# A change to a kernel

A Trainium2 kernel in raw Bass. Each change is traced through the code before it is run; then its result is given, and at the end why.

## The inputs

From the reference program:

~~~python
kernel_name = 'mk_prb_d1_jaxref_r4_b4c94a'
~~~

The reference program's inputs, by name, type and shape:

~~~text
L0_attn_x: float32 [4, 2048, 256]
L0_attn_Wq: float32 [256, 256]
L0_attn_bq: float32 [256]
L0_attn_Wk: float32 [256, 256]
L0_attn_bk: float32 [256]
L0_attn_Wv: float32 [256, 256]
L0_attn_bv: float32 [256]
L0_attn_Wp: float32 [256, 256]
L0_attn_bp: float32 [256]
L0_attn_bias_table: float32 [499, 16]
L0_attn_temperature: float32 [1]
L0_ffn_w1: float32 [1024, 256]
L0_ffn_b1: float32 [1024]
L0_ffn_w2: float32 [256, 1024]
L0_ffn_b2: float32 [256]
~~~

## The kernel

This version passes the check below. Parts that the changes do not touch are left out, as marked.

~~~python
from contextlib import ExitStack
import concourse.bass as bass
from concourse import mybir
ALU = mybir.AluOpType
ACT = mybir.ActivationFunctionType
AX = mybir.AxisListType
F32 = mybir.dt.float32
BF16 = mybir.dt.bfloat16
F16 = mybir.dt.float16
P = 128
BATCH, TOKENS, EMB = 4, 2048, 256
HEADS = 16
HDIM = EMB // HEADS
HIDDEN = 1024
TABLE = 499
EPS = 1e-5
KT = EMB // P
HT = HIDDEN // P
CHUNK = 512
TPC = CHUNK // P
CHUNKS = BATCH * TOKENS // CHUNK
CPB = TOKENS // CHUNK
NHEAD = BATCH * HEADS
QT = TOKENS // P
PARTS = 3
PAIRS = 6
SROWS = PAIRS * HDIM
MROWS = SROWS + PARTS
SLOTS = 3
VCOLS = 32
STEPS = QT
HALVES = 2
AHEAD = 4
FIRST_KEY = TOKENS - CHUNK
ORDER = "0m1m2v3"
WWIDE = CHUNK + 3 * P
REV = CHUNK + P - 2
DELTA = 1024
ITEMS = 2 * KT
LOW = 2.0 ** 11
X_SLOTS = 3
MADE = [("q", 0), ("q", 1), ("v", 0), ("v", 1), ("k", 0), ("k", 1)]
SPLIT = [i for i, (what, _) in enumerate(MADE) if what != "v"]
TURN_BANKS = (0, 1, 2)
ATT_BANK = 3
MAX_BANKS = (4, 6)
ALL_CHUNKS = QT * CPB
ALL_UNITS = QT * HALVES
ATT_STEP, PEAK_STEP = 3, STEPS - AHEAD + 2
ATT_AT, PEAK_AT = CPB * (ATT_STEP - 1), CPB * (PEAK_STEP - 1)
def place_of(chunk):
    return chunk + (chunk >= ATT_AT) + (chunk >= PEAK_AT)
ATT_PLACE, PEAK_PLACE, FIRST_PEAK_PLACE = ATT_AT, PEAK_AT + 1, -1 - CPB
CHUNK_AT = {place_of(c): c for c in range(-CPB, ALL_CHUNKS)}
def bank_at(place):
    return TURN_BANKS[place % 3]
def high_half(x):
    v = x.bitcast(BF16)
    return v[(slice(None),) * (len(v.shape) - 1) + (slice(1, None, 2),)]
def at_least(engine, sem, value):
    if isinstance(value, int) and value <= 0:
        return
    engine.wait_ge(sem, value)
def build(nc, x, wq, bq, wk, bk, wv, bv, wp, bp, table, temperature, w1, b1, w2, b2, out):
    with ExitStack() as ctx:
        def sb(name, shape, dt=F32):
            return ctx.enter_context(nc.sbuf_tensor(name, shape, dt))
        def sem(name):
            return ctx.enter_context(nc.semaphore(name))
        parts_dram = nc.dram_tensor("parts_dram", [2, PARTS, BATCH * EMB, TOKENS], BF16).ap()
        base_dram = nc.dram_tensor("base_dram", [BATCH * TOKENS, EMB], F32).ap()
        delta_dram = nc.dram_tensor("delta_dram", [2, HEADS, DELTA], F32).ap()
# ... lines 73 to 110 left out
        q_stack = stack_room[:, 0]
        k_stack = stack_room[:, 1]
# ... lines 113 to 132 left out
        delta = room[0:HEADS, DELTA:2 * DELTA]
        delta_rev = room[0:HEADS, 2 * DELTA:3 * DELTA]
# ... lines 135 to 139 left out
        ps = ctx.enter_context(nc.psum_tensor("ps", [P, 8, CHUNK], F32))
# ... lines 141 to 149 left out
        sign_turned = sem("sign_turned")
# ... lines 151 to 154 left out
        delta_ok = sem("delta_ok")
        delta_stored = sem("delta_stored")
# ... lines 157 to 161 left out
        xt_turned = sem("xt_turned")
# ... lines 163 to 170 left out
        h_taken = sem("h_taken")
        y_ready = sem("y_ready")
        y_taken = [sem("y_taken0"), sem("y_taken1")]
# ... lines 174 to 180 left out
        base_stored = sem("base_stored")
        part_stored = [sem("part_stored0"), sem("part_stored1")]
        stack_loaded = sem("stack_loaded")
        bias_max_loaded = sem("bias_max_loaded")
        bias_exp_loaded = sem("bias_exp_loaded")
        ones_ok = sem("ones_ok")
        unit_ready = sem("unit_ready")
        unit_done = sem("unit_done")
# ... lines 189 to 213 left out
        PROJ_LOADS, LOADS = 7, 7
        AHEAD_OF_TURNS = 6
        SIGN_GROUPS = HT * KT // TPC
        block = ctx.enter_context(nc.Block())
        @block.sync
        def _(sp):
            def row(v):
                return bass.AP(tensor=v.tensor, offset=v.offset, ap=[[0, P], [1, v.shape[0]]])
            def weight(w):
                return w.rearrange("(t p) c -> p t c", p=P)
# ... lines 224 to 226 left out
            sp.dma_start(bq_col[:, :], bq.rearrange("(t p) -> p t", p=P),
                         allow_slow_non_contiguous=True).then_inc(proj_loaded, 16)
            sp.dma_start(bk_col[:, :], bk.rearrange("(t p) -> p t", p=P),
                         allow_slow_non_contiguous=True).then_inc(proj_loaded, 16)
            sp.dma_start(bv_row[:, :], row(bv)).then_inc(proj_loaded, 16)
            sp.dma_start(wv_sb[:], weight(wv)).then_inc(proj_loaded, 16)
            sp.dma_start(wk_sb[:], weight(wk)).then_inc(proj_loaded, 16)
            sp.dma_start(w_raw[0].rearrange("p (t c) -> p t c", t=HT), w1.rearrange("(t p) c -> p t c", p=P)).then_inc(w1_loaded, 16)
            sp.dma_start(table_in[:, 0:3], table[0:3 * P, :].rearrange("(t p) h -> p t h", p=P)).then_inc(w_loaded, 16)
            sp.dma_start(table_in[0:TABLE - 3 * P, 3], table[3 * P:TABLE, :]).then_inc(w_loaded, 16)
            sp.dma_start(b1_col[:, :], b1.rearrange("(t p) -> p t", p=P),
                         allow_slow_non_contiguous=True).then_inc(w_loaded, 16)
            sp.dma_start(b2_row[:, :], row(b2)).then_inc(w_loaded, 16)
            sp.dma_start(bp_row[:, :], row(bp)).then_inc(w_loaded, 16)
            sp.dma_start(w_raw[1].rearrange("p (t c) -> p t c", t=KT), w2.rearrange("(t p) c -> p t c", p=P)).then_inc(w_loaded, 16)
            sp.dma_start(wproj[:], weight(wp)).then_inc(w_loaded, 16)
            def load_x(c):
                sp.wait_ge(x_loaded, 16 * c)
                sp.dma_start(x_in[:, bass.ds(c % X_SLOTS, 1)], x_rows[:, bass.ds(c, 1)]).then_inc(x_loaded, 16)
            def store_parts(c):
                rows = (c // CPB) * EMB
                cols = (c % CPB) * CHUNK
                for i in range(ITEMS):
                    sp.wait_ge(split_ok, ITEMS * c + i + 1)
                    dst = parts_dram[i // KT, :, bass.ds(rows + (i % KT) * P, P), bass.ds(cols, CHUNK)]
                    sp.dma_start(dst.rearrange("a r c -> r a c"), qk_part[:, i % 2]).then_inc(part_stored[i % 2], 16)
            def store_base(c):
                sp.wait_ge(base_ok, c + 1)
                sp.dma_start(base_rows[:, bass.ds(c, 1)], base[:]).then_inc(base_stored, 16)
            load_x(1)
            load_x(2)
            store_parts(0)
            store_parts(1)
            sp.wait_ge(delta_ok, 1)
            sp.dma_start(delta_dram[0], delta).then_inc(delta_stored, 16)
            sp.dma_start(delta_dram[1], delta_rev).then_inc(delta_stored, 16)
            store_base(0)
            load_x(3)
            with sp.Fori(2, CHUNKS - 2) as c:
                store_parts(c)
                store_base(c - 1)
                load_x(c + 2)
            for c in range(CHUNKS - 2, CHUNKS):
                store_parts(c)
                store_base(c - 1)
            store_base(CHUNKS - 1)
            for i in range(2):
                sp.wait_ge(part_stored[i], 16 * 2 * CHUNKS)
            sp.wait_ge(base_stored, 16 * CHUNKS)
            sp.wait_ge(delta_stored, 2 * 16)
            def load_stack(n):
                slot = n % SLOTS
                at_least(sp, stack_loaded, 16 * 12 * n)
                at = 0
                for a in range(PARTS):
                    k = PARTS - a
                    for j in range(k):
                        sp.dma_start(q_stack[at + j * HDIM:at + (j + 1) * HDIM, bass.ds(slot, 1), :],
                                     parts_dram[0, a, bass.ds(n * HDIM, HDIM), :]).then_inc(stack_loaded, 16)
                    for j in range(k):
                        sp.dma_start(k_stack[at + j * HDIM:at + (j + 1) * HDIM, bass.ds(slot, 1), :],
                                     parts_dram[1, j, bass.ds(n * HDIM, HDIM), :]).then_inc(stack_loaded, 16)
                    at += k * HDIM
            def toeplitz(which, n, width):
                r = delta_dram[which, bass.ds(n % HEADS, 1), 0:width]
                return bass.AP(tensor=r.tensor, offset=r.offset, ap=[[1, P], [1, width]])
            def load_bias_max(n):
                if not isinstance(n, int) or n > 0:
                    sp.wait_ge(unit_done, ALL_UNITS * (n - 1) + 4 * HALVES)
                sp.dma_start(bias_max[:, :], toeplitz(0, n, WWIDE)).then_inc(bias_max_loaded, 16)
            def load_bias_exp(n):
                at_least(sp, scores_biased, 4 * n)
                sp.dma_start(bias_exp[:, :], toeplitz(1, n, CHUNK)).then_inc(bias_exp_loaded, 16)
            def load_peak(n):
                sp.wait_ge(peak_copied, n + 1)
                dst = q_stack[SROWS:MROWS, bass.ds(n % SLOTS, 1), :].rearrange("a s (t p) -> a (s t) p", p=P)
                sp.dma_start(dst, peak_rows[:, :]).then_inc(peak_loaded, 16)
            load_stack(0)
            load_bias_max(0)
            load_stack(1)
            load_bias_max(1)
            load_peak(0)
            def head_loads(n, stack=True, peaks_too=True):
                if stack:
                    at_least(sp, scores_ready, ALL_CHUNKS * n)
                    load_stack(n + 2)
                load_bias_exp(n)
                if stack:
                    load_bias_max(n + 2)
                if peaks_too:
                    load_peak(n + 1)
            head_loads(0)
            with sp.Fori(1, NHEAD - 2) as n:
                head_loads(n)
            head_loads(NHEAD - 2, stack=False)
            head_loads(NHEAD - 1, stack=False, peaks_too=False)
            def load_base(g, j):
                sp.dma_start(base_in[:, j], base_rows[:, bass.ds(g, 1)]).then_inc(base_loaded[j], 16)
            def store_out(g, j):
                sp.wait_ge(out_ok, g + 1)
                sp.dma_start(out_rows[:, bass.ds(g, 1)], base_in[:, j]).then_inc(out_stored[j], 16)
            load_base(0, 0)
            load_base(1, 1)
# ... lines 330 to 339 left out
        def _(pe):
            def turn_x(c):
                pe.wait_ge(xn_ok, c + 1)
                for k in range(KT):
                    at_least(pe, xt_ok, KT * c - KT + k + 1)
                    for t in range(TPC):
                        last = pe.transpose(ps[:, k, t * P:(t + 1) * P], xn[:, t, k * P:(k + 1) * P], ident[:, :])
                    last.then_inc(xt_turned, 1)
            def qkv(c, items=range(len(MADE))):
                if items[0] == 0:
                    pe.wait_ge(xt_ok, KT * (c + 1))
                for i in items:
                    what, j = MADE[i]
                    if i < 4:
                        at_least(pe, h_taken, HT * c - 4 + (i + 2) % 4 + 1)
                    else:
                        pe.wait_ge(qkv_taken, 6 * c + i - 3)
                    bank = 2 + i % 4
                    if what != "v":
                        w = wq_sb if what == "q" else wk_sb
                        for k in range(KT):
                            last = pe.matmul(ps[:, bank, :], w[:, k, j * P:(j + 1) * P], xt[:, k, :],
                                             start=(k == 0), stop=(k == KT - 1))
                    else:
                        for t in range(2):
                            tile = 2 * j + t
                            for k in range(KT):
                                last = pe.matmul(ps[:, bank, t * EMB:(t + 1) * EMB], xt[:, k, tile * P:(tile + 1) * P],
                                                 wv_sb[:, k, :], start=(k == 0), stop=(k == KT - 1))
                    last.then_inc(qkv_ready, 1)
            def hidden(c, tiles):
                if tiles[0] == 0:
                    pe.wait_ge(xt_parts_ok, KT * (c + 1))
                for m in tiles:
                    i = len(MADE) + m
                    if m < 4:
                        pe.wait_ge(qkv_taken, 6 * c + i - 3)
                    else:
                        pe.wait_ge(h_taken, HT * c + m - 3)
                    for k in range(KT):
                        cols = slice(m * P, (m + 1) * P)
                        pe.matmul(ps[:, 2 + i % 4, :], sign1[:, k, cols], xt_high[:, k, :],
                                  start=(k == 0), stop=False)
                        last = pe.matmul(ps[:, 2 + i % 4, :], sign1_low[:, k, cols], xt_low[:, k, :],
                                         start=False, stop=(k == KT - 1))
                    last.then_inc(h_ready, 1)
            def ffn_out(c):
                for j in range(2):
                    at_least(pe, y_taken[j], c)
                    for t in range(2):
                        tile = 2 * j + t
                        cols = slice(tile * P, (tile + 1) * P)
                        for m in range(HT):
                            if tile == 0:
                                pe.wait_ge(hid_parts_ok, HT * c + m + 1)
                            parts = (high_half(hid[:, m, cols]), high_half(hid_rest[:, m, cols]), hid_low[:, m, cols])
                            for a, h in enumerate(parts):
                                last = pe.matmul(ps[:, 6 + j, t * EMB:(t + 1) * EMB], h, sign2[:, m, :],
                                                 start=(m == 0 and a == 0), stop=(m == HT - 1 and a == PARTS - 1))
                    last.then_inc(y_ready, 1)
            def turn_signs(which, groups):
                pe.wait_ge(signs_ok, which + 1)
                for g in groups:
                    if g >= 2:
                        pe.wait_ge(sign_copied, SIGN_GROUPS * which + g - 1)
                    for j in range(TPC):
                        if not which:
                            k, t = g % KT, (g // KT) * TPC + j
                            at = (t * KT + k) * P
                        else:
                            k, t = g % KT, (g // KT) * TPC + j
                            at = (k * HT + t) * P
                        last = pe.transpose(ps[:, g % 2, :].bitcast(BF16)[:, j * P:(j + 1) * P],
                                            signs[which][:, at:at + P], ident16[:, :])
                    last.then_inc(sign_turned, 1)
            def with_signs(c, which):
                if c > 0:
                    pe.wait_ge(xt_ok, KT * (c + 1))
                    turn_signs(which, range(2))
                    qkv(c, range(2))
                else:
                    qkv(c, range(2))
                    turn_signs(which, range(2))
                    qkv(c, range(2, 4))
                turn_signs(which, range(2, SIGN_GROUPS))
                qkv(c, range(4 if c == 0 else 2, len(MADE)))
                pe.wait_ge(sign_copied, SIGN_GROUPS * (which + 1))
            first, second = range(HT // 2), range(HT // 2, HT)
            pe.wait_ge(ident_ok, 2)
# ... lines 429 to 440 left out
            pe.wait_ge(table_copied, 1)
            ffn_out(0)
            pe.wait_ge(alpha2_turned, 1)
            for k in range(KT):
                last = pe.matmul(ps[:, 0, k * P:(k + 1) * P], all_ones, diag[:, k], start=True, stop=True)
            last.then_inc(alpha2_turned, 1)
            hidden(1, first)
            pe.wait_ge(alpha2_copied, 1)
            turn_x(2)
            hidden(1, second)
            def chunk(c):
                qkv(c)
                ffn_out(c - 1)
                hidden(c, first)
                turn_x(c + 1)
                hidden(c, second)
            with pe.Fori(2, CHUNKS - 1) as c:
                chunk(c)
            qkv(CHUNKS - 1)
            ffn_out(CHUNKS - 2)
            hidden(CHUNKS - 1, range(HT))
            ffn_out(CHUNKS - 1)
            for j in range(2):
                pe.wait_ge(y_taken[j], CHUNKS)
            pe.wait_ge(ones_ok, 3)
            def bank_free(n, place):
                before = place - 3
                first, final = (isinstance(n, int) and n == k for k in (0, NHEAD - 1))
                if before == ATT_PLACE and not first:
                    pe.wait_ge(att_ok, n)
                elif before == PEAK_PLACE and not final:
                    pe.wait_ge(peak_copied, n + 2)
                elif before == FIRST_PEAK_PLACE and first:
                    pe.wait_ge(peak_copied, 1)
                else:
                    if before in (ATT_PLACE, PEAK_PLACE):
                        before -= 3
                    if before >= -CPB:
                        pe.wait_ge(exp_done, ALL_CHUNKS * n + CPB + CHUNK_AT[before] + 1)
            def unit(n, s, half):
                if s == 0 and half == 0:
                    pe.wait_ge(stack_loaded, 16 * 12 * (n + 1))
                at_least(pe, unit_done, ALL_UNITS * n + HALVES * s + half - 1)
                for j in range(2):
                    at = (2 * half + j) * CHUNK
                    last = pe.matmul(ps[:, MAX_BANKS[half] + j, :],
                                     q_stack[0:SROWS, bass.ds(n % SLOTS, 1), s * P:(s + 1) * P],
                                     k_stack[0:SROWS, bass.ds(n % SLOTS, 1), at:at + CHUNK], start=True, stop=True)
                last.then_inc(unit_ready, 1)
            def turn_peak(n, body, place):
                pe.wait_ge(peak_split, n + 1)
                bank_free(body, place)
                pe.transpose(ps[:, bank_at(place), :].bitcast(BF16)[:, 0:P],
                             peak_parts[:].rearrange("p a t -> p (a t)"), ident16[:, :]).then_inc(peak_turned, 1)
            def turn_att(n):
                pe.wait_ge(att_copied, n + 1)
                if isinstance(n, int) and n == NHEAD - 1:
                    pe.wait_ge(exp_done, ALL_CHUNKS * NHEAD)
                    pe.wait_ge(att_ok, n)
                else:
                    bank_free(n + 1, ATT_PLACE)
                for t in range(TPC):
                    last = pe.transpose(ps[:, bank_at(ATT_PLACE), t * P:(t + 1) * P], att_t[:, t * P:(t + 1) * P],
                                        ident[:, :])
                last.then_inc(att_turned, 1)
            def scores(n, kt, c, body, chunk):
                if kt == 0 and c == 0:
                    pe.wait_ge(peak_loaded, 16 * (n + 1))
                bank_free(body, place_of(chunk))
                pe.matmul(ps[:, bank_at(place_of(chunk)), :],
                          k_stack[0:MROWS, bass.ds(n % SLOTS, 1), kt * P:(kt + 1) * P],
                          q_stack[0:MROWS, bass.ds(n % SLOTS, 1), c * CHUNK:(c + 1) * CHUNK],
                          start=True, stop=True).then_inc(scores_ready, 1)
            def times_v(n, kt):
                pe.wait_ge(exp_done, ALL_CHUNKS * n + CPB * (kt + 1))
                if kt % 8 == 0:
                    pe.wait_ge(v_copied, 2 * n + kt // 8 + 1)
                if kt == 0:
                    at_least(pe, att_copied, n)
                for c in range(CPB):
                    last = pe.matmul(ps[c * VCOLS:(c + 1) * VCOLS, ATT_BANK, :], v_ones[:, kt, :],
                                     exps[:, kt % 2, c * CHUNK:(c + 1) * CHUNK], start=(kt == 0), stop=(kt == QT - 1))
                last.then_inc(pv_done, 1)
            def head(n, first=False, ahead2=True, ahead1=True, more=True):
                for kt in range(1, STEPS + 1):
                    if kt == ATT_STEP and not first:
                        turn_att(n - 1)
                    if kt == PEAK_STEP and ahead1:
                        turn_peak(n + 1, n, PEAK_PLACE)
                    half = 0
                    for turn in ORDER:
                        if turn == "m":
                            if kt <= STEPS - AHEAD:
                                if ahead1:
                                    unit(n + 1, kt + AHEAD - 1, half)
                            elif ahead2:
                                unit(n + 2, kt - (STEPS - AHEAD) - 1, half)
                            half += 1
                        elif turn == "v":
                            times_v(n, kt - 1)
                        elif kt < STEPS:
                            scores(n, kt, int(turn), n, CPB * (kt - 1) + int(turn))
                        elif more:
                            scores(n + 1, 0, int(turn), n, CPB * (kt - 1) + int(turn))
            for s in range(STEPS):
                for half in range(HALVES):
                    unit(0, s, half)
            for s in range(AHEAD):
                for half in range(HALVES):
                    unit(1, s, half)
                if s == 0:
                    turn_peak(0, 0, FIRST_PEAK_PLACE)
            for c in range(CPB):
                scores(0, 0, c, 0, c - CPB)
            head(0, first=True)
            with pe.Fori(1, NHEAD - 2) as n:
                head(n)
            head(NHEAD - 2, ahead2=False)
            head(NHEAD - 1, ahead2=False, ahead1=False, more=False)
            turn_att(NHEAD - 1)
            pe.wait_ge(att_ok, NHEAD)
            def turn_o(g, i):
                pe.wait_ge(o_copied, g + 1)
                for k in range(KT):
                    at_least(pe, ot_ok[k], g - 1)
                    for t in range(TPC):
                        last = pe.transpose(ps[:, 2 * i + k, t * P:(t + 1) * P], o_in[i][:, t, k * P:(k + 1) * P],
                                            ident[:, :])
                    last.then_inc(o_turned, 1)
            def project(g, i):
                for k in range(KT):
                    pe.wait_ge(ot_ok[k], g + 1)
                at_least(pe, out_ok, g - 1)
                for j in range(2):
                    for t in range(2):
                        for k in range(KT):
                            tile = 2 * j + t
                            last = pe.matmul(ps[:, 4 + 2 * i + j, t * EMB:(t + 1) * EMB],
                                             o_t[i][:, k, tile * P:(tile + 1) * P],
                                             wproj[:, k, :], start=(k == 0), stop=(k == KT - 1))
                    last.then_inc(proj_ready, 1)
            def pair(r, more=True):
                turn_o(2 * r + 1, 1)
                project(2 * r, 0)
                if more:
                    turn_o(2 * r + 2, 0)
                project(2 * r + 1, 1)
# ... lines 588 to 593 left out
        def _(act):
            def turned_signs(which, groups=range(SIGN_GROUPS)):
                for g in groups:
                    act.wait_ge(sign_turned, SIGN_GROUPS * which + g + 1)
                    src = ps[:, g % 2, :].bitcast(BF16)[:, 0:CHUNK]
                    k, t = g % KT, (g // KT) * TPC
# ... lines 600 to 607 left out
            def root(c):
                act.wait_ge(var_ok, c + 1)
                act.activation(std[:, :], moments[:, :, 1], ACT.Sqrt, bias=eps_col[:, 0:1]).then_inc(std_ok, 1)
            def take_xt(c):
                at_least(act, qkv_ready, 6 * c)
                at_least(act, xt_parts_ok, KT * c)
                for k in range(KT):
                    act.wait_ge(xt_turned, KT * c + k + 1)
                    act.activation(xt[:, k, :], ps[:, k, :], ACT.Copy).then_inc(xt_ok, 1)
            def gelus(c, tiles):
                if tiles[0] == 0:
                    at_least(act, y_ready, 2 * c)
                for m in tiles:
                    act.wait_ge(h_ready, HT * c + m + 1)
                    act.activation(hid[:, m, :], ps[:, 2 + (len(MADE) + m) % 4, :], ACT.Gelu,
                                   bias=b1_col[:, m:m + 1], scale=alpha1[:, m:m + 1]).then_inc(h_taken, 1)
            def parts_qk(c, items=range(ITEMS)):
                for i in items:
                    at, s = ITEMS * c + i, i % 2
                    act.wait_ge(qkv_taken, 6 * c + SPLIT[i] + 1)
                    at_least(act, part_stored[s], 16 * (2 * c + i // 2))
                    act.activation(qk_part[:, s, 0, :], qk_val[:, s, :], ACT.Copy).then_inc(part1_ok, 1)
                    act.wait_ge(rest_ok, at + 1)
                    act.activation(qk_part[:, s, 1, :], qk_rest[:, s, :], ACT.Copy).then_inc(part2_ok, 1)
            def chunk(c):
                parts_qk(c)
                root(c + 1)
                gelus(c, range(HT // 2))
                take_xt(c + 1)
                gelus(c, range(HT // 2, HT))
# ... lines 638 to 657 left out
            def exp(n, kt):
                at_least(act, pv_done, QT * n + kt - 1)
                for c in range(CPB):
                    act.wait_ge(scores_ready, ALL_CHUNKS * n + CPB * kt + c + 1)
                    if c == 0 and kt >= QT - 4:
                        act.wait_ge(scores_biased, 4 * n + kt - (QT - 4) + 1)
                    place = place_of(CPB * (kt - 1) + c)
                    act.activation(exps[:, kt % 2, c * CHUNK:(c + 1) * CHUNK], ps[:, bank_at(place), :],
                                   ACT.Exp).then_inc(exp_done, 1)
            def take_att(n):
                act.wait_ge(pv_done, QT * (n + 1))
                act.activation(att_t[:, :], ps[:, ATT_BANK, :], ACT.Copy).then_inc(att_copied, 1)
            def take_peak(n):
                act.wait_ge(peak_turned, n + 1)
                at_least(act, peak_loaded, 16 * n)
                early = isinstance(n, int) and n == 0
                bank = bank_at(FIRST_PEAK_PLACE if early else PEAK_PLACE)
                act.activation(peak_rows[:, :], ps[:, bank, :].bitcast(BF16)[0:PARTS * QT, 0:P],
                               ACT.Copy).then_inc(peak_copied, 1)
            def head(n, first=False, ahead=True, more=True):
                for kt in range(1, STEPS + 1):
                    if kt == 1 and not first:
                        take_att(n - 1)
                    if kt == PEAK_STEP and ahead:
                        take_peak(n + 1)
                    if kt < STEPS:
                        exp(n, kt)
                    elif more:
                        exp(n + 1, 0)
# ... lines 687 to 694 left out
            def copy_o(g, i):
                at_least(act, o_turned, KT * (g - 1))
                for t in range(TPC):
                    last = act.activation(o_in[i][:, t, :].rearrange("p (h d) -> p h d", h=HEADS),
                                          vo[:, bass.ds((g // CPB) * HEADS, HEADS),
                                             bass.ds((g % CPB) * TPC + t, 1), :].rearrange("p h o d -> p h (o d)"),
                                          ACT.Copy)
                last.then_inc(o_copied, 1)
# ... lines 703 to 708 left out
        def _(dve):
            count = [0]
            def link(ins):
                count[0] += 1
                ins.then_inc(setup_step, 1)
                dve.wait_ge(setup_step, count[0])
# ... lines 715 to 733 left out
            LN_STEPS = TPC + 1
            def split_xt(c):
                at_least(dve, h_ready, HT * c)
                for k in range(KT):
                    done = 2 * (KT * c + k)
                    dve.wait_ge(xt_ok, KT * c + k + 1)
                    dve.tensor_copy(xt_high[:, k, :], xt[:, k, :]).then_inc(xt_step, 1)
                    dve.wait_ge(xt_step, done + 1)
                    dve.tensor_tensor(xt_rest[:, k, :], xt[:, k, :], xt_high[:, k, :], ALU.subtract).then_inc(xt_step, 1)
                    dve.wait_ge(xt_step, done + 2)
                    dve.tensor_scalar(xt_low[:, k, :], xt_rest[:, k, :], LOW, None, ALU.mult).then_inc(xt_parts_ok, 1)
            def take_qkv(c, items):
                for i in items:
                    what, j = MADE[i]
                    dve.wait_ge(qkv_ready, 6 * c + i + 1)
                    src = ps[:, 2 + i % 4, :]
                    if what != "v":
                        at = SPLIT.index(i)
                        s = at % 2
                        at_least(dve, split_ok, ITEMS * c + at - 1)
                        b = (bq_col if what == "q" else bk_col)[:, j:j + 1]
                        if what == "q":
                            dve.tensor_scalar(qk_val[:, s, :], src, b, scale[:, 0:1], ALU.add,
                                              ALU.mult).then_inc(qkv_taken, 1)
                        else:
                            dve.tensor_scalar(qk_val[:, s, :], src, b, None, ALU.add).then_inc(qkv_taken, 1)
                    else:
                        for t in range(2):
                            kt = (c % CPB) * TPC + 2 * j + t
                            last = dve.tensor_tensor(
                                vo[:, bass.ds((c // CPB) * HEADS, HEADS), bass.ds(kt, 1), :].rearrange("p h o d -> p h (o d)"),
                                src[:, t * EMB:(t + 1) * EMB].rearrange("p (h d) -> p h d", h=HEADS),
                                bv_row[:, :].rearrange("p (h d) -> p h d", h=HEADS), ALU.add)
                        last.then_inc(qkv_taken, 1)
            def split_hid(c, tiles=range(HT)):
                for m in tiles:
                    dve.wait_ge(h_taken, HT * c + m + 1)
                    dve.tensor_tensor(hid_rest[:, m, :], hid[:, m, :], high_half(hid[:, m, :]),
                                      ALU.subtract).then_inc(hid_step, 1)
                    if m % 2:
                        dve.wait_ge(hid_step, HT * c + m + 1)
                        for k in (m - 1, m):
                            dve.tensor_tensor(hid_low[:, k, :], hid_rest[:, k, :], high_half(hid_rest[:, k, :]),
                                              ALU.subtract).then_inc(hid_parts_ok, 1)
            def take_y(c):
                at_least(dve, base_stored, 16 * c)
                for j in range(2):
                    dve.wait_ge(y_ready, 2 * c + j + 1)
                    dve.tensor_tensor(base[:, 2 * j:2 * j + 2, :], ps[:, 6 + j, :].rearrange("p (t c) -> p t c", t=2),
                                      alpha2_row[:, None, :].to_broadcast([P, 2, EMB]), ALU.mult).then_inc(y_taken[j], 1)
            def sign(which):
                raw = w_raw[which]
                link(dve.tensor_scalar(negative, raw, 0.0, None, ALU.is_lt))
                dve.scalar_tensor_tensor(out=signs[which], in0=raw, scalar=0.0, in1=negative,
                                         op0=ALU.is_gt, op1=ALU.subtract).then_inc(signs_ok, 1)
            def mean(which, dst, tiles, length):
                raw = w_raw[which]
                dve.wait_ge(signs_ok, which + 1)
                link(dve.scalar_tensor_tensor(out=raw, in0=raw, scalar=-1.0, in1=raw, op0=ALU.mult, op1=ALU.max))
                link(dve.tensor_reduce(dst, raw.rearrange("p (t c) -> p t c", t=tiles), AX.X, ALU.add))
                return dve.tensor_scalar(dst, dst, 1.0 / length, None, ALU.mult)
            early, late = range(4), range(4, len(MADE))
            dve.memset(all_ones, 1.0)
            dve.memset(delta[:, :], 0.0)
            dve.memset(delta_rev[:, :], 0.0)
            link(dve.memset(eps_col[:, :], EPS))
            layernorm(0, 0)
# ... lines 801 to 806 left out
            take_qkv(0, range(2))
            mean(0, alpha1[:, :], HT, EMB).then_inc(alpha1_ok, 1)
            take_qkv(0, range(2, 4))
            split_xt(0)
# ... lines 811 to 829 left out
            dve.wait_ge(table_copied, 1)
            link(dve.tensor_scalar(delta[:, 0:TABLE], table_t[:, 0:TABLE], table_t[:, TABLE - 1:TABLE],
                                   scale[0:HEADS, 0:1], ALU.subtract, ALU.mult))
            dve.tensor_copy(delta_rev[:, 0:REV + 1], delta[:, REV::-1]).then_inc(delta_ok, 1)
            dve.wait_ge(alpha2_turned, 2)
            dve.tensor_copy(alpha2_row[:, :], ps[:, 0, 0:EMB]).then_inc(alpha2_copied, 1)
            dve.wait_ge(alpha2_copied, 1)
            take_y(0)
            split_hid(1)
            def chunk(c):
                take_qkv(c, early)
                split_xt(c)
                take_qkv(c, late)
                layernorm(c + 1, LN_STEPS * (c + 1))
                take_y(c - 1)
                split_hid(c)
            with dve.Fori(2, CHUNKS - 1) as c:
                chunk(c)
            take_qkv(CHUNKS - 1, early)
            split_xt(CHUNKS - 1)
            take_qkv(CHUNKS - 1, late)
            take_y(CHUNKS - 2)
            split_hid(CHUNKS - 1)
            take_y(CHUNKS - 1)
            dve.memset(v_ones[:, :, HDIM:VCOLS], 1.0).then_inc(ones_ok, 1)
            dve.memset(k_stack[SROWS:MROWS, :, :], 1.0).then_inc(ones_ok, 1)
            def units(n, s):
                if s == 0:
                    at_least(dve, peak_ok, n)
                for half in range(HALVES):
                    dve.wait_ge(unit_ready, ALL_UNITS * n + HALVES * s + half + 1)
                    bank = MAX_BANKS[half]
                    if s < 4 and half == 1:
                        dve.tensor_reduce(peaks[:, s, 2:3], ps[:, bank, :], AX.X, ALU.max)
                        if s == 0:
                            dve.wait_ge(bias_max_loaded, 16 * (n + 1))
                            dve.memset(wait_here[:, :], 0.0)
                        top = P * s + CHUNK - 1
                        stop = top - CHUNK
                        rev = bias_max[:, top:(stop if stop >= 0 else None):-1]
                        src = ps[:, bank + 1, :]
                        dve.tensor_tensor_reduce(out=src, in0=src, in1=rev, scale=1.0, scalar=-3.0e38,
                                                 op0=ALU.add, op1=ALU.max,
                                                 accum_out=peaks[:, s, 3:4]).then_inc(unit_done, 1)
                    else:
                        dve.tensor_reduce(peaks[:, s, 2 * half:2 * half + 2], ps[:, bank:bank + 2, :],
                                          AX.X, ALU.max).then_inc(unit_done, 1)
            def take_max(n):
                dve.wait_ge(unit_done, ALL_UNITS * (n + 1))
                at_least(dve, peak_split, n)
                dve.tensor_reduce(peak[:, :], peaks[:, :, :], AX.X, ALU.max).then_inc(peak_ok, 1)
            def bias_scores(n, kt):
                t = kt - (QT - 4)
                if t == 0:
                    dve.wait_ge(bias_exp_loaded, 16 * (n + 1))
                dve.wait_ge(scores_ready, ALL_CHUNKS * n + CPB * kt + 1)
                width = P * (t + 1)
                bank = bank_at(place_of(CPB * (kt - 1)))
                dve.tensor_tensor(ps[:, bank, 0:width], ps[:, bank, 0:width], bias_exp[:, width - 1::-1],
                                  ALU.add).then_inc(scores_biased, 1)
            def normalise(n):
                dve.wait_ge(att_turned, n + 1)
                att = ps[:, bank_at(ATT_PLACE), :].rearrange("p (t c d) -> p t c d", t=TPC, c=CPB)
                dve.reciprocal(rden[:, :, :], att[:, :, :, HDIM]).then_inc(rden_ok, 1)
                dve.wait_ge(rden_ok, n + 1)
                dst = vo[:, bass.ds(n, 1), :, :].rearrange("p n (c t) d -> p t (n c) d", t=TPC)
                for t in range(TPC):
                    last = dve.tensor_tensor(dst[:, t], att[:, t, :, 0:HDIM],
                                             rden[:, t, :, None].to_broadcast([P, CPB, HDIM]), ALU.mult)
                last.then_inc(att_ok, 1)
            def head(n, first=False, ahead2=True, ahead1=True):
                for kt in range(1, STEPS + 1):
                    if QT - 4 <= kt < STEPS:
                        bias_scores(n, kt)
                    if kt == ATT_STEP and not first:
                        normalise(n - 1)
                    if kt <= STEPS - AHEAD:
                        if ahead1:
                            units(n + 1, kt + AHEAD - 1)
                            if kt == STEPS - AHEAD:
                                take_max(n + 1)
                    elif ahead2:
                        units(n + 2, kt - (STEPS - AHEAD) - 1)
            for s in range(STEPS):
                units(0, s)
            take_max(0)
            for s in range(AHEAD):
                units(1, s)
            head(0, first=True)
            with dve.Fori(1, NHEAD - 2) as n:
                head(n)
            head(NHEAD - 2, ahead2=False)
            head(NHEAD - 1, ahead2=False, ahead1=False)
            normalise(NHEAD - 1)
            def take_o(g, i):
                at_least(dve, proj_ready, 2 * (g - 1))
                for k in range(KT):
                    dve.wait_ge(o_turned, KT * g + k + 1)
                    dve.tensor_copy(o_t[i][:, k, :], ps[:, 2 * i + k, :]).then_inc(ot_ok[k], 1)
            def sum_out(g, r, i):
                dve.wait_ge(base_loaded[i], 16 * (r + 1))
                for j in range(2):
                    dve.wait_ge(proj_ready, 2 * g + j + 1)
                    dst = base_in[:, i, 2 * j:2 * j + 2, :].rearrange("p t c -> p (t c)")
                    last = dve.tensor_tensor(dst, ps[:, 4 + 2 * i + j, :], dst, ALU.add)
                last.then_inc(out_ok, 1)
            def pair(r, more=True):
                take_o(2 * r + 1, 1)
                sum_out(2 * r, r, 0)
                if more:
                    take_o(2 * r + 2, 0)
                sum_out(2 * r + 1, r, 1)
# ... lines 942 to 947 left out
        def _(pool):
            def convert(out, in_):
                shape = list(in_.shape)
                zero = zeros[:, 0:1] if len(shape) == 2 else zeros[:, None, 0:1]
                return pool.tensor_tensor(out, in_, zero.to_broadcast(shape), ALU.add)
            for m in (ident, ident16):
                pool.memset(m[:, :], 0.0).then_inc(split_step, 1)
            pool.memset(peak_parts[:], 0.0).then_inc(ones_ok, 1)
            pool.memset(zeros[:, :], 0.0).then_inc(split_step, 1)
            pool.wait_ge(split_step, 3)
# ... lines 958 to 960 left out
            def add_base(c):
                slot = bass.ds(c % X_SLOTS, 1)
                for j in range(2):
                    pool.wait_ge(y_taken[j], c + 1)
                pool.tensor_tensor(base[:], base[:], x_in[:, slot].rearrange("p a t c -> p (a t) c"),
                                   ALU.add).then_inc(base_step, 1)
                pool.wait_ge(base_step, c + 1)
                pool.tensor_tensor(base[:], base[:], b2_row[:, None, :].to_broadcast([P, TPC, EMB]),
                                   ALU.add).then_inc(base_ok, 1)
            def rests_qk(c):
                for i in range(ITEMS):
                    at, s = ITEMS * c + i, i % 2
                    pool.wait_ge(part1_ok, at + 1)
                    pool.tensor_tensor(qk_rest[:, s, :], qk_val[:, s, :], qk_part[:, s, 0, :],
                                       ALU.subtract).then_inc(rest_ok, 1)
                    pool.wait_ge(part2_ok, at + 1)
                    pool.tensor_tensor(qk_part[:, s, 2, :], qk_rest[:, s, :], qk_part[:, s, 1, :],
                                       ALU.subtract).then_inc(split_ok, 1)
# ... lines 979 to 984 left out
            def copy_v(n, part):
                at_least(pool, pv_done, QT * n - (8 if part == 0 else 0))
                rows = slice(8 * part, 8 * part + 8)
                convert(v_ones[:, rows, 0:HDIM],
                                 vo[:, bass.ds(n, 1), rows, :].rearrange("p n t d -> p (n t) d")).then_inc(v_copied, 1)
            def split_peak(n):
                pool.wait_ge(peak_ok, n + 1)
# ... lines 992 to 1012 left out
_INS = ['L0_attn_x', 'L0_attn_Wq', 'L0_attn_bq', 'L0_attn_Wk', 'L0_attn_bk', 'L0_attn_Wv', 'L0_attn_bv', 'L0_attn_Wp',
        'L0_attn_bp', 'L0_attn_bias_table', 'L0_attn_temperature', 'L0_ffn_w1', 'L0_ffn_b1', 'L0_ffn_w2', 'L0_ffn_b2']
def kernel(**inputs):
# ... lines 1016 to 1021 left out
    for name in _INS:
        a = _np.ascontiguousarray(inputs[name])
        arrays[f"in_{name}_dram"] = a
        args.append(nc.dram_tensor(f"in_{name}_dram", a.shape, _mybir.dt.from_np(a.dtype), kind="ExternalInput").ap())
    args.append(nc.dram_tensor("out_0_dram", (BATCH, TOKENS, EMB), F32, kind="ExternalOutput").ap())
# ... lines 1027 to 1030 left out
~~~

## The check

Each version is built for the chip and then run in the instruction-level simulator with its race detector on. The run must end, and the outputs must be finite and agree with the reference within bounds. A version can fail by a data race, a semaphore race, a deadlock, NaN or inf, wrong values, a read of memory that it has not written, or a refusal by the build. The simulator fills memory that was never written with NaN and refuses most reads of bytes that still belong to an earlier tile.

## Change 1, to the kernel above

~~~diff
--- before.py
+++ after.py
@@ -44,6 +44,8 @@
 TURN_BANKS = (0, 1, 2)
 ATT_BANK = 3
 MAX_BANKS = (4, 6)
+FIRST_MAX_BANKS = (4, 2)
+EARLY = 7
 ALL_CHUNKS = QT * CPB
 ALL_UNITS = QT * HALVES
 ATT_STEP, PEAK_STEP = 3, STEPS - AHEAD + 2
@@ -52,6 +54,8 @@
     return chunk + (chunk >= ATT_AT) + (chunk >= PEAK_AT)
 ATT_PLACE, PEAK_PLACE, FIRST_PEAK_PLACE = ATT_AT, PEAK_AT + 1, -1 - CPB
 CHUNK_AT = {place_of(c): c for c in range(-CPB, ALL_CHUNKS)}
+def max_bank(head, half):
+    return (FIRST_MAX_BANKS if isinstance(head, int) and head == 0 else MAX_BANKS)[half]
 def bank_at(place):
     return TURN_BANKS[place % 3]
 def high_half(x):
@@ -253,27 +257,6 @@
             def store_base(c):
                 sp.wait_ge(base_ok, c + 1)
                 sp.dma_start(base_rows[:, bass.ds(c, 1)], base[:]).then_inc(base_stored, 16)
-            load_x(1)
-            load_x(2)
-            store_parts(0)
-            store_parts(1)
-            sp.wait_ge(delta_ok, 1)
-            sp.dma_start(delta_dram[0], delta).then_inc(delta_stored, 16)
-            sp.dma_start(delta_dram[1], delta_rev).then_inc(delta_stored, 16)
-            store_base(0)
-            load_x(3)
-            with sp.Fori(2, CHUNKS - 2) as c:
-                store_parts(c)
-                store_base(c - 1)
-                load_x(c + 2)
-            for c in range(CHUNKS - 2, CHUNKS):
-                store_parts(c)
-                store_base(c - 1)
-            store_base(CHUNKS - 1)
-            for i in range(2):
-                sp.wait_ge(part_stored[i], 16 * 2 * CHUNKS)
-            sp.wait_ge(base_stored, 16 * CHUNKS)
-            sp.wait_ge(delta_stored, 2 * 16)
             def load_stack(n):
                 slot = n % SLOTS
                 at_least(sp, stack_loaded, 16 * 12 * n)
@@ -294,6 +277,35 @@
                 if not isinstance(n, int) or n > 0:
                     sp.wait_ge(unit_done, ALL_UNITS * (n - 1) + 4 * HALVES)
                 sp.dma_start(bias_max[:, :], toeplitz(0, n, WWIDE)).then_inc(bias_max_loaded, 16)
+            load_x(1)
+            load_x(2)
+            store_parts(0)
+            store_parts(1)
+            sp.wait_ge(delta_ok, 1)
+            sp.dma_start(delta_dram[0], delta).then_inc(delta_stored, 16)
+            sp.dma_start(delta_dram[1], delta_rev).then_inc(delta_stored, 16)
+            store_base(0)
+            load_x(3)
+            with sp.Fori(2, CHUNKS - 2) as c:
+                store_parts(c)
+                store_base(c - 1)
+                load_x(c + 2)
+            store_parts(CHUNKS - 2)
+            store_base(CHUNKS - 3)
+            for i in range(2):
+                sp.wait_ge(part_stored[i], 16 * 2 * CPB)
+            sp.wait_ge(delta_stored, 2 * 16)
+            sp.wait_ge(sign_turned, 2 * SIGN_GROUPS)
+            sp.wait_ge(xt_turned, KT * CHUNKS)
+            load_stack(0)
+            load_bias_max(0)
+            load_stack(1)
+            store_parts(CHUNKS - 1)
+            store_base(CHUNKS - 2)
+            store_base(CHUNKS - 1)
+            for i in range(2):
+                sp.wait_ge(part_stored[i], 16 * 2 * CHUNKS)
+            sp.wait_ge(base_stored, 16 * CHUNKS)
             def load_bias_exp(n):
                 at_least(sp, scores_biased, 4 * n)
                 sp.dma_start(bias_exp[:, :], toeplitz(1, n, CHUNK)).then_inc(bias_exp_loaded, 16)
@@ -301,9 +313,6 @@
                 sp.wait_ge(peak_copied, n + 1)
                 dst = q_stack[SROWS:MROWS, bass.ds(n % SLOTS, 1), :].rearrange("a s (t p) -> a (s t) p", p=P)
                 sp.dma_start(dst, peak_rows[:, :]).then_inc(peak_loaded, 16)
-            load_stack(0)
-            load_bias_max(0)
-            load_stack(1)
             load_bias_max(1)
             load_peak(0)
             def head_loads(n, stack=True, peaks_too=True):
@@ -383,7 +392,7 @@
                         last = pe.matmul(ps[:, 2 + i % 4, :], sign1_low[:, k, cols], xt_low[:, k, :],
                                          start=False, stop=(k == KT - 1))
                     last.then_inc(h_ready, 1)
-            def ffn_out(c):
+            def ffn_out(c, between=None):
                 for j in range(2):
                     at_least(pe, y_taken[j], c)
                     for t in range(2):
@@ -396,7 +405,11 @@
                             for a, h in enumerate(parts):
                                 last = pe.matmul(ps[:, 6 + j, t * EMB:(t + 1) * EMB], h, sign2[:, m, :],
                                                  start=(m == 0 and a == 0), stop=(m == HT - 1 and a == PARTS - 1))
+                            if between and m % 2 and (t, m) != (1, HT - 1):
+                                between(tile * HT // 2 + m // 2)
                     last.then_inc(y_ready, 1)
+                    if between:
+                        between((2 * j + 1) * HT // 2 + HT // 2 - 1)
             def turn_signs(which, groups):
                 pe.wait_ge(signs_ok, which + 1)
                 for g in groups:
@@ -459,10 +472,23 @@
             qkv(CHUNKS - 1)
             ffn_out(CHUNKS - 2)
             hidden(CHUNKS - 1, range(HT))
-            ffn_out(CHUNKS - 1)
-            for j in range(2):
-                pe.wait_ge(y_taken[j], CHUNKS)
-            pe.wait_ge(ones_ok, 3)
+            def unit(n, s, half):
+                if s == 0 and half == 0:
+                    pe.wait_ge(stack_loaded, 16 * 12 * (n + 1))
+                at_least(pe, unit_done, ALL_UNITS * n + HALVES * s + half - 1)
+                for j in range(2):
+                    at = (2 * half + j) * CHUNK
+                    bank = max_bank(n, half) + j
+                    last = pe.matmul(ps[:, bank, :],
+                                     q_stack[0:SROWS, bass.ds(n % SLOTS, 1), s * P:(s + 1) * P],
+                                     k_stack[0:SROWS, bass.ds(n % SLOTS, 1), at:at + CHUNK], start=True, stop=True)
+                last.then_inc(unit_ready, 1)
+            def early_unit(i):
+                if i == 2:
+                    pe.wait_ge(h_taken, HT * CHUNKS)
+                if i >= 2:
+                    unit(0, (i - 2) // HALVES, (i - 2) % HALVES)
+            ffn_out(CHUNKS - 1, early_unit)
             def bank_free(n, place):
                 before = place - 3
                 first, final = (isinstance(n, int) and n == k for k in (0, NHEAD - 1))
@@ -477,16 +503,6 @@
                         before -= 3
                     if before >= -CPB:
                         pe.wait_ge(exp_done, ALL_CHUNKS * n + CPB + CHUNK_AT[before] + 1)
-            def unit(n, s, half):
-                if s == 0 and half == 0:
-                    pe.wait_ge(stack_loaded, 16 * 12 * (n + 1))
-                at_least(pe, unit_done, ALL_UNITS * n + HALVES * s + half - 1)
-                for j in range(2):
-                    at = (2 * half + j) * CHUNK
-                    last = pe.matmul(ps[:, MAX_BANKS[half] + j, :],
-                                     q_stack[0:SROWS, bass.ds(n % SLOTS, 1), s * P:(s + 1) * P],
-                                     k_stack[0:SROWS, bass.ds(n % SLOTS, 1), at:at + CHUNK], start=True, stop=True)
-                last.then_inc(unit_ready, 1)
             def turn_peak(n, body, place):
                 pe.wait_ge(peak_split, n + 1)
                 bank_free(body, place)
@@ -542,9 +558,12 @@
                             scores(n, kt, int(turn), n, CPB * (kt - 1) + int(turn))
                         elif more:
                             scores(n + 1, 0, int(turn), n, CPB * (kt - 1) + int(turn))
-            for s in range(STEPS):
+            for s in range(EARLY, STEPS):
                 for half in range(HALVES):
                     unit(0, s, half)
+            for j in range(2):
+                pe.wait_ge(y_taken[j], CHUNKS)
+            pe.wait_ge(ones_ok, 3)
             for s in range(AHEAD):
                 for half in range(HALVES):
                     unit(1, s, half)
@@ -775,9 +794,9 @@
                         for k in (m - 1, m):
                             dve.tensor_tensor(hid_low[:, k, :], hid_rest[:, k, :], high_half(hid_rest[:, k, :]),
                                               ALU.subtract).then_inc(hid_parts_ok, 1)
-            def take_y(c):
+            def take_y(c, which=range(2)):
                 at_least(dve, base_stored, 16 * c)
-                for j in range(2):
+                for j in which:
                     dve.wait_ge(y_ready, 2 * c + j + 1)
                     dve.tensor_tensor(base[:, 2 * j:2 * j + 2, :], ps[:, 6 + j, :].rearrange("p (t c) -> p t c", t=2),
                                       alpha2_row[:, None, :].to_broadcast([P, 2, EMB]), ALU.mult).then_inc(y_taken[j], 1)
@@ -849,16 +868,15 @@
             split_xt(CHUNKS - 1)
             take_qkv(CHUNKS - 1, late)
             take_y(CHUNKS - 2)
-            split_hid(CHUNKS - 1)
-            take_y(CHUNKS - 1)
             dve.memset(v_ones[:, :, HDIM:VCOLS], 1.0).then_inc(ones_ok, 1)
             dve.memset(k_stack[SROWS:MROWS, :, :], 1.0).then_inc(ones_ok, 1)
+            split_hid(CHUNKS - 1)
             def units(n, s):
                 if s == 0:
                     at_least(dve, peak_ok, n)
                 for half in range(HALVES):
                     dve.wait_ge(unit_ready, ALL_UNITS * n + HALVES * s + half + 1)
-                    bank = MAX_BANKS[half]
+                    bank = max_bank(n, half)
                     if s < 4 and half == 1:
                         dve.tensor_reduce(peaks[:, s, 2:3], ps[:, bank, :], AX.X, ALU.max)
                         if s == 0:
@@ -910,7 +928,12 @@
                                 take_max(n + 1)
                     elif ahead2:
                         units(n + 2, kt - (STEPS - AHEAD) - 1)
-            for s in range(STEPS):
+            for s in range(EARLY):
+                units(0, s)
+                if s == 2:
+                    take_y(CHUNKS - 1, (0,))
+            take_y(CHUNKS - 1, (1,))
+            for s in range(EARLY, STEPS):
                 units(0, s)
             take_max(0)
             for s in range(AHEAD):
~~~

### Trace

1. Hunks in order.
- Constants: `FIRST_MAX_BANKS = (4, 2)`, `EARLY = 7`, and `max_bank(head, half)`, which gives head 0 banks 4,5 and 2,3.
- SP: stack loads 0 and 1 and `load_bias_max(0)` move ahead of `store_parts(CHUNKS - 1)`. New waits are on `part_stored`, `sign_turned` and `xt_turned`.
- PE: `ffn_out` gains `between`; `unit` moves up; `early_unit` issues head-0 units inside `ffn_out(15)`; the `y_taken` and `ones_ok` waits move behind the head-0 units.
- DVE: `take_y` gains `which`; the memsets of `v_ones` and `k_stack` precede `split_hid(15)`; `units(0, 0..6)` interleave with the two halves of `take_y(15)`.

2. Numbers: CHUNKS=16, CPB=4, HT=8, KT=2, HALVES=2, ALL_UNITS=32. `between(tile * HT // 2 + m // 2)` for odd m gives 0..3, 4..6, 8..11, 12..14. The skipped (t, m)=(1, 7) calls come after `y_ready`, as 7 and 15. `early_unit` drops i=0,1, so i=2..15 issues units 0..13, that is s=0..6 with both halves. The later loop starts at `EARLY`=7, so no unit is missed or repeated.

3. Are banks 2–5 free at unit 0? `hidden(15)` uses `2 + i % 4` with i=6..13, banks 2..5, read by the gelus. At i==2 PE waits `h_taken >= 128`, all eight tiles of all sixteen chunks. DVE reads of qkv(15) in those banks ended too: `hidden` for m=0..3 waited `qkv_taken` up to 6c+6. Banks 6 and 7 belong to `ffn_out` and are not in `FIRST_MAX_BANKS`. Free.

4. Does a unit break the open accumulation in bank 6 or 7? Per the Trainium skill's PSUM page, a `first_mm` clears bits over its own 2 KiB bank only. Units start in banks 2–5, so the partial sums in 6/7 keep their bits.

5. Reuse among units: unit u waits `unit_done >= u - 1`, so units 0..u-2 are finished, and u-2 is the previous user of the same pair. DVE reads 4,5 while PE writes 2,3 and the reverse. DVE takes its bank from the same `max_bank(n, half)`; n is the Python 0 in both places, while `n + 1` or a loop value gives `MAX_BANKS`. In-place `tensor_tensor_reduce` for s<4 uses bank+1=3, inside the pair.

6. Handover to head 1: unit(1,0,0) in banks 4,5 waits `unit_done >= 31`, covering unit 30, the last user of 4,5. unit(1,0,1) goes to 6,7, behind the moved `y_taken[j] >= 16` waits on both j. Closed.

7. Do scores collide with head 0's banks 2,3? `scores(0,0,0,...)` has place -4, bank `-4 % 3`=2, and `bank_free(0,-4)` has before=-7, so it emits no wait. DVE may still read unit 31 in bank 2? PE has by then passed unit(1,0,1), which waits `unit_done >= 32`. That also clears bank 3 for `times_v`. `turn_peak(0)` uses bank 1, untouched by the units.

8. Deadlock between PE and DVE in the interleave. DVE finishes `split_hid(15)` first, which needs only `h_taken`, so PE's `hid_parts_ok` waits are met.
- PE: units 0 and 1 in tile 0; 2, 3, 4 in tile 1; `y_ready` reaches 31; unit 5.
- DVE `units(0, 0..2)` needs `unit_ready` 6, which is unit 5; unit 5 needs `unit_done` 4, from s=0,1. Then `take_y(15,(0,))` finds `y_ready` 31.
- j=1 needs `y_taken[1] >= 15`, given by `take_y(14)`. Unit 8 needs `unit_done` 7, which DVE gives after `take_y`.
- Unit 13 at i=15 needs `unit_done` 12, and `y_ready` 32 is already posted. DVE takes half 1 after s=6. Unit 14 needs 13. No cycle.

9. Does SP's new place stall anything in a circle? `take_y(15)` waits `base_stored >= 240`, so `store_base(14)`, which SP reaches after the stack loads and `store_parts(15)`. The loads need `xt_turned >= 32`, issued by PE in chunk 14's `turn_x(15)`, before unit 0. `store_parts(15)` needs ACT `parts_qk(15)` and Pool, which need SP's own stores only in alternation. ACT's gelus(15) may be delayed by this, but `load_stack(1)` waits only on `stack_loaded >= 192`, DMA completions. PE's unit 0 needs that same 192. `load_bias_max(0)` precedes both, so DVE's `bias_max_loaded >= 16` is met. `store_base(13)` stays before the new waits, which `take_y(14)` leans on. It drains.

10. Is `parts_dram` written before `load_stack(0)` and `(1)` read it? Heads 0 and 1 read rows 0..31 over all tokens, so chunks 0..3. Each of the two semaphores gets two stores per chunk: 8 stores, 128, and the code waits `16 * 2 * CPB`=128. The Trainium skill's DMA page warns that two DMAs in flight on one semaphore can fill a count early. Here ACT refills slot s only after `part_stored[s] >= 16 * (2 * c + i // 2)`, so the next store on that semaphore follows completion of the last. Chunks 14 and 15 write batch 3's rows, disjoint. `delta_stored >= 32` covers the Toeplitz read.

11. What does the stack room share bytes with? The allocations at lines 73–110 and 113–132 are left out. The printed `delta` sits in `room`. The waits ahead of these loads name the readers of signs (`sign_turned`, 2*SIGN_GROUPS), xn (`xt_turned`, 32 = the last turn) and delta (`delta_stored`). PE's turns follow `xn_ok` and `signs_ok`, so the DVE writes are ordered transitively. Whether another live buffer shares these bytes, or those of `bias_max`, cannot be read here.

12. The moved memsets: `k_stack[SROWS:MROWS]` is rows 96..98, disjoint from the stack loads into 0..95. DVE issues it after `take_y(14)`, whose `y_ready` 30 comes from `ffn_out(14)`, behind `turn_x(15)` and all sign turns on PE. So transposed tenants of the room are done. `v_ones` is first read in `times_v`; any alias of it is unseen. `ones_ok >= 3` still precedes `turn_peak` and all `scores`; units read only 0:SROWS.

13. `base`: `take_y(15,(0,))` writes half after `base_stored` 240; Pool's `add_base(15)` waits both `y_taken`. `store_base(15)` follows `base_ok` 16. Unchanged order.

14. Operands are of the same kinds as before; `between=None` leaves the loop body as it was.

15. No fault follows from the printed lines. The riskiest new access is the head-0 units in banks 2–5 during `ffn_out(15)`, closed by `pe.wait_ge(h_taken, HT * CHUNKS)`, with bank 2's return to scores closed by `unit_done >= 32`. The residual doubt is a hidden SBUF alias under the early stack loads, which would be a data race. The forecast is a pass.

Verdict before the run: it passes the check (chance of passing: 79 in 100).

### Result

The version passed the check.

## Why change 1 passed

A near version deadlocked:

~~~text
DeadlockException: Deadlock detected!
simulate(): machine quiescent with 65 timeline(s) still parked — deadlock:
  core 0 I-1322: parked on SemWait { wait: SyncWait { sync_type: semaphore, id: 149, ant_name: Some("unit_done"), wait_mode: sem_ge_imm, wait_value: Some(9), wait_reg: None }, receive_overhead_ns: 29 }
  core 0 I-1341: parked on Device
~~~

From that version to this one:

~~~diff
--- before.py
+++ after.py
@@ -406,5 +406,5 @@
                                 last = pe.matmul(ps[:, 6 + j, t * EMB:(t + 1) * EMB], h, sign2[:, m, :],
                                                  start=(m == 0 and a == 0), stop=(m == HT - 1 and a == PARTS - 1))
-                            if between and m % 2 and m < HT - 1:
+                            if between and m % 2 and (t, m) != (1, HT - 1):
                                 between(tile * HT // 2 + m // 2)
                     last.then_inc(y_ready, 1)
~~~

The most fragile place is the count of head-0 units that `ffn_out(CHUNKS - 1, early_unit)` hands out. `unit` waits `unit_done >= ALL_UNITS * n + HALVES * s + half - 1`, which assumes that every lower unit was issued.

The condition `(t, m) != (1, HT - 1)` keeps that true. It drops only indices 7 and 15 from the inner call, and the call behind `y_ready` supplies them. Indices 0..15 each come once, so `early_unit` issues units 0..13 and the later loop starts at `EARLY`, unit 14.

The near version's `m < HT - 1` also drops m=7 at t=0: indices 3 and 11, units 1 and 9. Before unit 10 the PE has then issued units 0 and 2 to 8, eight in all. `units` adds one `unit_done` per unit, so the count stops at 8, while unit 10 (s=5, half=0) waits for 9. That is the message's `unit_done` with `wait_value: Some(9)`; I-1322 is likely this PE wait. The message does not say what I-1341 is. The rule comes from the code: a counting wait needs every increment it counts.

Before that stop, the DVE would also have matched its `unit_ready` counts to the wrong units and banks; no message shows this.

The trace in hindsight. The forecast was right. Step 2 decided it: 0..3, 4..6, 8..11, 12..14 plus 7 and 15 are sixteen indices, hence units 0..13. Step 8 then ran the waits through; unit 13's wait for 12 is right.

Step 9's "`load_bias_max(0)` precedes both" holds for the issue of the load: SP issues it before `load_stack(1)` and before `store_parts(CHUNKS - 1)`, whose first stores ACT's `parts_qk(15)` waits for ahead of the gelus(15) that unit 0 needs. The DVE's own `bias_max_loaded` wait of 16 covers its read of `bias_max`.

Steps 11 and 12 rest partly on left-out allocations. The result settles the doubt about an SBUF alias under the early stack loads for the simulator only; on a chip it is not run.

To carry over. When units of a counted sequence are slotted into another loop through a computed index, list every index for both halves of the loop. Then check each skipped call against the one that replaces it, and each unit's wait value against the units already issued.
